# A change to a kernel

A Trainium2 kernel in Tile for eight cores. Each change is traced through the code before it is run; then its result is given, and at the end why.

## The inputs

From the reference program:

~~~python
kernel_name = 'mk_adaln_attn_ffn_d1_seqx_r4_66250a'
~~~

The reference program's inputs, by name, type and shape, before any split over the cores:

~~~text
x: bfloat16 [32, 256, 256]
cond_8: bfloat16 [32, 8]
L0_cond_W_base: bfloat16 [256, 256]
L0_cond_b_base: bfloat16 [256]
L0_cond_As: bfloat16 [8, 16, 256]
L0_cond_Bs: bfloat16 [8, 256, 16]
L0_attn_Wq: bfloat16 [256, 256]
L0_attn_Wk: bfloat16 [256, 256]
L0_attn_Wv: bfloat16 [256, 256]
L0_attn_Wb: bfloat16 [16, 256]
L0_attn_Wo: bfloat16 [256, 256]
L0_attn_conv_q: bfloat16 [256, 4]
L0_attn_conv_k: bfloat16 [256, 4]
L0_attn_conv_v: bfloat16 [256, 4]
L0_attn_o_norm_w: bfloat16 [16]
L0_cond2_weight: bfloat16 [8, 256, 256]
L0_cond2_mask: bfloat16 [256, 256]
L0_cond2_bias: bfloat16 [256]
L0_ffn_W_fc: bfloat16 [1024, 256]
L0_ffn_W_proj: bfloat16 [256, 1024]
~~~

## The kernel

This version passes the check below. Parts that the changes do not touch are left out, as marked.

~~~python
import numpy as np
import concourse.bass as bass
import concourse.tile as tile
from concourse import mybir
from concourse.replica_groups import PhysicalAddress, get_dma_mask_from_physical, logical_to_physical_core_id
F32 = mybir.dt.float32
BF = mybir.dt.bfloat16
ACT = mybir.ActivationFunctionType
ALU = mybir.AluOpType
AX = mybir.AxisListType
def input_shard_spec():
    ax = ("core_a", "core_b", "hbm")
    return {"x": (ax, None, None), "cond_8": (ax, None)}
def _lif_count(y):
    mem, n = 0.0, 0
    for _ in range(5):
# ... lines 17 to 19 left out
def _lif_thresholds():
    res = []
    for c in range(1, 6):
        lo, hi = 0.0, 4.0
        for _ in range(80):
            mid = 0.5 * (lo + hi)
            if _lif_count(mid) >= c:
                hi = mid
            else:
# ... lines 29 to 34 stand in the diff
    ones = (p[:, None] // 16 == p[None, :] // 16).astype(np.float64)
    ist = (p[:, None] % 16 == np.arange(16)[None, :]).astype(np.float64)
    tri = (np.arange(16)[None, :] >= p[:, None] % 16).astype(np.float64)
# ... lines 38 to 45 stand in the diff
    src = arm.pa
    dst_phys = logical_to_physical_core_id(base % 128, arm.node_id_4, trn_type="TRN2")
    dst = PhysicalAddress.from_phys(dst_phys, node_id=arm.node_id_4)
    return dst.pnc, dst.rid, get_dma_mask_from_physical(src.phys, dst_phys)
def _route_from(arm, base, r):
    a = logical_to_physical_core_id(base % 128 + r, arm.node_id_4, trn_type="TRN2")
    b = logical_to_physical_core_id(base % 128, arm.node_id_4, trn_type="TRN2")
    return get_dma_mask_from_physical(a, b)
def kernel(tc, ins, outs):
    nc = tc.nc
    NG, NB = 2, 2
    NN = 2 * NB
    out = outs[0]
    V, S, P, T, D = nc.vector, nc.scalar, nc.gpsimd, nc.tensor, nc.sync
    table = nc.inline_tensor(_const_table(), name="consts_tbl")
    from contextlib import ExitStack
# ... lines 62 to 79 stand in the diff
        D.dma_start(xn[:, 0:4, :], xsrc[:, 0:4, :])
        early0 = cp.tile([128, 8192], BF, name="early0", tag="exB1")
        early1 = cp.tile([128, 8192], BF, name="early1", tag="exC1")
        offs = [0, 0]
        def carve(which, n):
            o = offs[which]
            offs[which] += n
# ... lines 87 to 95 left out
        S.dma_start(as_n, ins["L0_cond_As"][:, :, :].flatten_outer_dims())
# ... lines 97 to 123 left out
        wfc_n = ld_rows("L0_ffn_W_fc", D, 1024)
        wpj_n = ld_rows("L0_ffn_W_proj", D, 256)
        def zeroed(tag):
            t = cp.tile([128, 64, 128], BF, name="ex" + tag, tag="ex" + tag)
            P.memset(t[:].rearrange("p a b -> p (a b)").bitcast(F32), 0.0)
            return t
        exA0 = zeroed("A0")
        with nc.allow_non_contiguous_dma("small parameter loads"):
            P.dma_start(y_bc[:], ins["cond_8"][:, :].flatten().unsqueeze(0).to_broadcast([128, 32]))
            P.dma_start(bias2[:], ins["L0_cond2_bias"][:].rearrange("(n p) -> p n", p=128))
            P.dma_start(onw[:], ins["L0_attn_o_norm_w"][:].unsqueeze(1))
        kqis = []
        for gi in range(NG):
            t = gp.tile([128, 3, 2, NB, 256], BF, name="kqi", tag=f"kqi{gi}")
            P.tensor_copy(t[:, 1].rearrange("p n b (i s) -> p (n b i) s", s=16), ist.unsqueeze(1).to_broadcast([128, 64, 16]))
            kqis.append(t)
        exA = [exA0, zeroed("A1")]
# ... lines 141 to 152 stand in the diff
        V.tensor_copy(bb32, bbase[:])
        def transposes(dst_view, blocks, scale=None, act=False):
            for i0 in range(0, len(blocks), 8):
                bl = blocks[i0:i0 + 8]
                pt = ps.tile([128, 8, 128], BF, name="tp", tag="mm")
                for j, a in enumerate(bl):
                    T.transpose(pt[:, j, :], a, ident)
                if act and scale is None:
                    S.copy(dst_view(i0, i0 + len(bl)), pt[:, 0:len(bl), :])
                elif scale is None:
                    V.tensor_copy(dst_view(i0, i0 + len(bl)), pt[:, 0:len(bl), :])
                else:
                    V.tensor_scalar(dst_view(i0, i0 + len(bl)), pt[:, 0:len(bl), :], scale, None, op0=ALU.mult)
        xT = cp.tile([128, 2, 4, 256], BF, name="xT")
        def do_xT(gi):
            for ct in range(2):
                pt = ps.tile([128, 4, 128], BF, name="tp", tag="mm")
                for j in range(4):
                    T.transpose(pt[:, j, :], xn[:, gi * 4 + j, ct * 128:(ct + 1) * 128], ident)
                V.tensor_copy(xT[:, ct, gi * 2:gi * 2 + 2, :].rearrange("p b l -> p (b l)"), pt[:].rearrange("p a b -> p (a b)"))
        def wT(name, nat, nrow, ncol, scale=None, act=False):
            t = cp.tile([128, ncol // 128, nrow], BF, name=name)
            R, C = nrow // 128, ncol // 128
            flat = t[:].rearrange("p c (r q) -> p (c r) q", q=128)
            transposes(lambda a, b: flat[:, a:b, :], [nat[:, r, c * 128:(c + 1) * 128] for c in range(C) for r in range(R)], scale, act)
            return t
        do_xT(0)
        asT = wT("asT", as_n.unsqueeze(1), 128, 256)
        wbT = wT("wbT", wb_n, 256, 256)
# ... lines 182 to 188 stand in the diff
            t = cp.tile([128, 2, 4, 256], BF, name=f"wtap{j}", tag=f"wtap{j}")
            for ot in range(2):
                for ct in range(2):
                    pb = bank()
                    T.matmul(pb[:], nat[:, ot, ct * 128:(ct + 1) * 128], dg[:, ot].rearrange("p k o -> p (k o)"), start=True, stop=True)
                    if ct:
                        S.copy(t[:, ct, :, ot * 128:(ot + 1) * 128], pb[:].rearrange("p (k o) -> p k o", k=4))
                    else:
                        V.tensor_copy(t[:, ct, :, ot * 128:(ot + 1) * 128], pb[:].rearrange("p (k o) -> p k o", k=4))
            wtap[j] = t
        make_tap(1, wk_n)
        wbetaT = cp.tile([128, 2, 16], BF, name="wbetaT")
        pt = ps.tile([128, 2, 16], BF, name="tp", tag="mm")
        for ct in range(2):
            T.transpose(pt[:, ct, :], wbeta_n[:, ct * 128:(ct + 1) * 128], cst[0:16, 0:16])
        V.tensor_copy(wbetaT[:], pt[:])
        w = {}
        def late_weights():
            V.tensor_copy(b232, bias2[:])
            po_ = bank("po_")
            T.matmul(po_[:, 0:1], rep16, onw[:], start=True, stop=True)
            V.tensor_copy(onw32, po_[:, 0:1])
            dy = carve(1, 4096).rearrange("p (g b o) -> p g b o", g=8, b=4)
            yv = y_bc[:].rearrange("p (b g) -> p b g", g=8)
            for g in range(8):
                P.tensor_tensor(dy[:, g], yv[:, :, g].unsqueeze(2).to_broadcast([128, 4, 128]),
                                ident.unsqueeze(1).to_broadcast([128, 4, 128]), op=ALU.mult)
            w["maskT"] = wT("maskT", mask_n, 256, 256, act=True)
            yield
            w["wfcT"] = wT("wfcT", wfc_n, 1024, 256, act=True)
            yield
            w["wpjT"] = wT("wpjT", wpj_n, 256, 1024, act=True)
            yield
            wbot = cp.tile([128, 2, 4, 256], BF, name="wbot")
            w["wbot"] = wbot
            for tt in range(2):
                for ot in range(2):
                    pb = bank()
                    for g in range(8):
                        T.matmul(pb[:], w2_n[:, g, ot, tt * 128:(tt + 1) * 128], dy[:, g].rearrange("p b o -> p (b o)"), start=(g == 0), stop=(g == 7))
                    wr = gp.tile([128, 512], F32, name="wr", tag="ln", bufs=2)
                    S.copy(wr[:], pb[:])
                    P.tensor_tensor(wbot[:, tt, :, ot * 128:(ot + 1) * 128], wr[:].rearrange("p (b o) -> p b o", b=4),
# ... lines 232 to 237 stand in the diff
            b0 = gi * NB
            pm = bank()
            for ct in range(2):
                T.matmul(pm[:], asT[:, ct, :], xT[:, ct, b0:b0 + NB, :].rearrange("p b l -> p (b l)"), start=(ct == 0), stop=(ct == 1))
            ms = gp.tile([128, NB, 256], BF, name="ms", tag=f"s11{gi}")
            for b in range(NB):
                S.activation(ms[:, b, :], pm[:, b * 256:(b + 1) * 256], ACT.Copy, scale=cond2x[:, b0 + b:b0 + b + 1])
            hT = gp.tile([128, 2, NB, 259], BF, name="hT", tag=f"s3{gi}")
            V.memset(hT[:, :, :, 0:3], 0.0)
            for ot in range(2):
                ph = bank()
                for ct in range(2):
                    T.matmul(ph[:], wbT[:, ct, ot * 128:(ot + 1) * 128], xT[:, ct, b0:b0 + NB, :].rearrange("p b l -> p (b l)"), start=(ct == 0), stop=False)
                T.matmul(ph[:], bsT[:, 0, ot * 128:(ot + 1) * 128], ms[:].rearrange("p b l -> p (b l)"), start=False, stop=True)
                V.tensor_scalar(hT[:, ot, :, 3:259], ph[:].rearrange("p (b l) -> p b l", b=NB), bb32[:, ot:ot + 1], None, op0=ALU.add)
# ... lines 253 to 294 stand in the diff
            n = 0
            for ct in range(2):
                for k in range(4):
                    T.matmul(pc[:], wtap[j][:, ct, k, ht * 128:(ht + 1) * 128], g["hT"][:, ct, :, k:k + 256], start=(n == 0), stop=(n == 7))
                    n += 1
            S.activation(dst, pc[:].rearrange("p (b l) -> p b l", b=NB), ACT.Silu)
        def stage_vv(gi):
            g = st[gi]
            vT = gp.tile([128, 2, NB, 256], BF, name="vT", tag=f"s3v{gi}" if False else f"s4{gi}")
            for ht in range(2):
                conv(g, 2, ht, vT[:, ht])
            P.tensor_tensor(vT[:].rearrange("p n b l -> p (n b l)"), vT[:].rearrange("p n b l -> p (n b l)"), g["rb"][:].rearrange("p n b l -> p (n b l)"), op=ALU.mult)
            g["vT"] = vT
        def stage_qq(gi):
            g = st[gi]
# ... lines 310 to 322 stand in the diff
            for h in range(8):
                sl = slice(16 * h, 16 * h + 16)
                D.dma_start(dst[sl, g0:g1, sl], sv[sl, g0:g1])
        def expand_v(dst, src, g0, g1):
            n = g1 - g0
            V.tensor_tensor(dst[:, g0:g1, :].rearrange("p g (h x) -> p g h x", x=16),
                            src.rearrange("p (g x) -> p g x", x=16)[:, g0:g1].unsqueeze(2).to_broadcast([128, n, 8, 16]),
                            ones16.rearrange("p (h x) -> p h x", x=16).unsqueeze(1).to_broadcast([128, n, 8, 16]), op=ALU.mult)
        def kf(gi, a):
            return st[gi]["kqi"][:, a].rearrange("p n b l -> p (n b l)")
        def stage_e1(gi):
            g = st[gi]
            expand(exA[gi], kf(gi, 0))
        def stage_g(gi):
            g = st[gi]
# ... lines 338 to 344 stand in the diff
                    for n in range(NN):
                        grp = n * 16 + i4 * 4 + i
                        o0 = (i * NN + n) * 32
                        T.matmul(pg[:, o0:o0 + 32], A[:, grp, :], kall[:, 0:2, grp * 16:grp * 16 + 16], start=True, stop=True)
                pf = pg[:].rearrange("p (g a t) -> p g a t", a=2, t=16)
                sl = slice(i4 * 4, i4 * 4 + 4)
                if gi == 0:
                    V.tensor_scalar(gc[:, sl].rearrange("p i n t -> p (i n) t"), pf[:, :, 0, :], -1.0, None, op0=ALU.mult)
                else:
                    S.mul(gc[:, sl].rearrange("p i n t -> p (i n) t"), pf[:, :, 0, :], -1.0)
                S.copy(kc[:, sl].rearrange("p i n t -> p (i n) t"), pf[:, :, 1, :])
            g["kc"] = kc
            gii = gp.tile([128, 16, NN, 16], BF, name="gii", tag=f"s7{gi}")
            dg_ = dp.tile([8, 16, 16, 64], BF, name="dg_", tag="dg_")
            D.dma_start(dg_[:].rearrange("h s i x -> (h s) (i x)"), gc[:].rearrange("p i n t -> p (i n t)"))
            for h in range(8):
                D.dma_start(gii[16 * h:16 * h + 16].rearrange("i s n t -> i s (n t)"), dg_[h].rearrange("s i x -> i s x"))
            g["gii"] = gii
        def stage_qk(gi):
            g = st[gi]
            A = exA[gi]
            qf = kf(gi, 2)
            qc = gp.tile([128, 16, NN, 16], BF, name="qc", tag=f"s5{gi}")
            for half in range(2):
                pg = bank()
                for q in range(32):
                    grp = (q % NN) * 16 + half * 8 + q // NN
                    T.matmul(pg[:, q * 16:q * 16 + 16], A[:, grp, :], qf[:, grp * 16:grp * 16 + 16], start=True, stop=True)
                V.tensor_tensor(qc[:, half * 8:half * 8 + 8].rearrange("p i n t -> p (i n) t"), pg[:].rearrange("p (g t) -> p g t", t=16), tri.unsqueeze(1).to_broadcast([128, 32, 16]), op=ALU.mult)
            g["qc"] = qc
        def stage_e2(gi):
            g = st[gi]
            if exps[gi] is None:
                exps[gi] = [zeroed("B1"), zeroed("C1")]
            B, C = exps[gi]
            expand(B, g["vT"][:].rearrange("p n b l -> p (n b l)"))
        def stage_e3(gi):
            expand(exps[gi][1], st[gi]["kc"][:].rearrange("p i n t -> p (i n t)"))
# ... lines 383 to 389 stand in the diff
                    i, n = half * 8 + q // NN, q % NN
# ... lines 391 to 397 stand in the diff
            P.tensor_copy(tt[:], eye16.unsqueeze(2).to_broadcast([128, 16, NN, 16]))
            for t in range(1, 16):
                pr = gp.tile([128, 15 * NN * 15], BF, name="pr", tag="pr")
                pv = pr[:, 0:t * NN * t].rearrange("p (j n s) -> p j n s", j=t, n=NN)
                V.tensor_tensor(pv, an[:, t, :, 0:t].unsqueeze(1).to_broadcast([128, t, NN, t]), tt[:, 0:t, :, 0:t], op=ALU.mult)
# ... lines 403 to 408 stand in the diff
                D.dma_start(dt_[h].rearrange("s i x -> i s x"), tt[16 * h:16 * h + 16].rearrange("i s n t -> i s (n t)"))
            D.dma_start(tcp[:].rearrange("p i n t -> p (i n t)"), dt_[:].rearrange("h s i x -> (h s) (i x)"))
            B = exps[gi][0]
            for h in range(8):
                sl = slice(16 * h, 16 * h + 16)
                D.dma_start(B[sl, :, sl], dt_[h].rearrange("s i (n t) -> s (i n) t", t=16))
            g["tcp"] = tcp
        def stage_w(gi):
            g = st[gi]
            B, C = exps[gi]
            tcp, vc = g["tcp"], g["vc"]
            wc = gp.tile([128, 16, NN, 16], BF, name="wc", tag=f"s1{gi}")
            for half in range(2):
                pw = bank()
                for q in range(32):
                    i, n = half * 8 + q // NN, q % NN
                    T.matmul(pw[:, q * 16:q * 16 + 16], C[:, i * NN + n, :], tcp[:, i, n, :], start=True, stop=True)
                if gi == 0:
                    S.mul(wc[:, half * 8:half * 8 + 8].rearrange("p i n t -> p (i n t)"), pw[:], -1.0)
                else:
                    V.tensor_scalar(wc[:, half * 8:half * 8 + 8].rearrange("p i n t -> p (i n t)"), pw[:], -1.0, None, op0=ALU.mult)
            expand(exA[gi], wc[:].rearrange("p i n t -> p (i n t)"))
            yield
            u0 = gp.tile([128, 16, NN, 16], BF, name="u0", tag=f"s12{gi}")
            for half in range(2):
                pw = bank()
                for q in range(32):
                    i, n = half * 8 + q // NN, q % NN
                    T.matmul(pw[:, q * 16:q * 16 + 16], B[:, i * NN + n, :], vc[:, i, n, :], start=True, stop=True)
                if gi == 0:
                    S.copy(u0[:, half * 8:half * 8 + 8].rearrange("p i n t -> p (i n t)"), pw[:])
                else:
                    V.tensor_copy(u0[:, half * 8:half * 8 + 8].rearrange("p i n t -> p (i n t)"), pw[:])
            g["u0"] = u0
        def stage_scan(gi):
            g = st[gi]
            A = exA[gi]
            B, C = exps[gi]
            cut = CUT * NN
            u0 = g["u0"]
            uc = gp.tile([128, 16, NN, 16], BF, name="uc", tag=f"s7{gi}")
# ... lines 450 to 467 stand in the diff
                    ui = u0[:, 0]
                if i < 15:
# ... lines 470 to 478 stand in the diff
                    expand(C, uc[:].rearrange("p i n t -> p (i n t)"), 0, cut)
        def stage_tail(gi):
            g = st[gi]
            B, C = exps[gi]
            expand_v(B, g["sc"][:].rearrange("p i n t -> p (i n t)"), CUT * NN, 64)
            expand_v(C, g["uc"][:].rearrange("p i n t -> p (i n t)"), CUT * NN, 64)
        def stage_out(gi, w):
            g = st[gi]
            A, E = exps[gi]
# ... lines 488 to 494 stand in the diff
                    n = ht * NB + b
                    for i in range(16):
                        o0 = b * 256 + i * 16
# ... lines 498 to 523 stand in the diff
            for ct in range(2):
                px = bank()
                for ht in range(2):
# ... lines 527 to 541 stand in the diff
            for ot in range(2):
                ph = bank()
                for b in range(NB):
                    for tt in range(2):
                        T.matmul(ph[:, b * 256:(b + 1) * 256], wbot[:, tt, b0 + b, ot * 128:(ot + 1) * 128], x2T[:, tt, b, :], start=(tt == 0), stop=(tt == 1))
                S.activation(h2[:, ot].rearrange("p b l -> p (b l)"), ph[:], ACT.Identity, bias=b232[:, ot:ot + 1])
                yield
            hfa = [cp.tile([128, 4, 512], BF, name="hf", tag=f"wtap{q}") for q in range(2)]
            hf = lambda f: hfa[f // 4][:, f % 4, :]
            for f in range(8):
                pf = bank()
                for ct in range(2):
                    T.matmul(pf[:], w["wfcT"][:, ct, f * 128:(f + 1) * 128], h2[:, ct].rearrange("p b l -> p (b l)"), start=(ct == 0), stop=(ct == 1))
                r = gp.tile([128, 512], BF, name="r", tag="sq", bufs=2)
                S.activation(r[:], pf[:], ACT.Relu)
# ... lines 557 to 563 stand in the diff
                    j = j2 * 2 + jj
# ... lines 565 to 595 stand in the diff
                pass
        def weave(main, side, n):
# ... lines 598 to 654 stand in the diff
~~~

## The check

Each version is built for the chip and then run in the instruction-level simulator with its race detector on. The run must end, and the outputs must be finite and agree with the reference within bounds. A version can fail by a data race, a semaphore race, a deadlock, NaN or inf, wrong values, a read of memory that it has not written, or a refusal by the build. The simulator fills memory that was never written with NaN and refuses most reads of bytes that still belong to an earlier tile. Tile gives a tile its slot at its first write; tiles of one tag take their slots in the order in which the code first writes them, while other ready work may be reordered; a deadlock over slots is found when the kernel is built.

## Change 1, to the kernel above

~~~diff
--- before.py
+++ after.py
@@ -29,6 +29,10 @@
                 lo = mid
         res.append(hi)
     return res
+def _sign_bias(th):
+    t = np.float32(th)
+    up = t if t > th else np.nextafter(t, np.float32(np.inf))
+    return -float(np.float32(2.0) * up - np.spacing(t))
 def _const_table():
     p = np.arange(128)
     ident = np.eye(128)
@@ -38,8 +42,9 @@
     eye16 = np.broadcast_to(np.eye(16).reshape(1, 256), (128, 256))
     sel = (np.arange(128)[None, :] // 16 == p[:, None]).astype(np.float64)
     sel16 = (np.arange(256)[None, :] // 16 == p[:, None]).astype(np.float64)
+    ind = np.concatenate([(p[:, None] // 16 + 8 * j == np.arange(16)[None, :]) for j in range(2)], axis=1).astype(np.float64)
     rep = (np.arange(128)[None, :] % 16 == p[:, None]).astype(np.float64)
-    return np.concatenate([ident, ones, ist, tri, eye16, sel, rep, sel16], axis=1).astype(np.float32)
+    return np.concatenate([ident, ones, ist, tri, eye16, sel, rep, sel16, ind, 5.0 * ident, 0.5 * ident], axis=1).astype(np.float32)
 NARM = 512
 CUT = 10
 def _route(arm, base):
@@ -62,18 +67,18 @@
     with ExitStack() as es:
         cp = es.enter_context(tc.sbuf_pool(name="cp", bufs=1))
         gp = es.enter_context(tc.sbuf_pool(name="gp", bufs=1))
-        ps = es.enter_context(tc.psum_pool(name="ps", bufs=4))
-        pu = es.enter_context(tc.psum_pool(name="pu", bufs=2))
-        pst = es.enter_context(tc.psum_pool(name="pst", bufs=1))
+        ps = es.enter_context(tc.psum_pool(name="ps", bufs=8))
         dp = es.enter_context(tc.tile_pool(name="dp", bufs=2, space=bass.MemorySpace.DRAM if hasattr(bass, "MemorySpace") else bass.MemoryType.DRAM))
         def bank(name="mm", dt=F32, w=512):
             return ps.tile([128, w], dt, name=name, tag="mm")
-        cst = cp.tile([128, 1056], BF, name="cst")
+        cst = cp.tile([128, 1344], BF, name="cst")
         P.dma_start(cst[:], table[:, :])
         ident, ones16 = cst[:, 0:128], cst[:, 128:256]
         ist, tri = cst[:, 256:272], cst[:, 272:288]
         sel8, rep16 = cst[0:8, 544:672], cst[0:16, 672:800]
         sel16 = cst[0:16, 800:1056]
+        ind = cst[:, 1056:1088].rearrange("p (a h) -> p a h", a=2)
+        ident5, identh = cst[:, 1088:1216], cst[:, 1216:1344]
         eye16 = cst[:, 288:544].rearrange("p (j t) -> p j t", j=16)
         xn = cp.tile([128, 8, 256], BF, name="xn")
         xsrc = ins["x"][:, :, :].rearrange("b (l p) c -> p (b l) c", p=128)
@@ -141,12 +146,13 @@
         exps = [[zeroed("B0"), zeroed("C0")], None]
         small = cp.tile([128, 16], F32, name="small")
         cond2x, bb32, b232, onw32 = small[:, 0:4], small[:, 4:6], small[:, 6:8], small[:, 8:9]
-        tiny = small[:, 9:10]
-        half_, nfloor, floor_ = small[:, 10:11], small[:, 11:12], small[:, 12:13]
-        V.memset(tiny, 1e-18)
+        half_, p2 = small[:, 9:10], small[:, 10:11]
+        thb = small[:, 11:16]
         V.memset(half_, 0.50000006)
-        V.memset(nfloor, -1.6e-17 * 16.0)
-        V.memset(floor_, 1.6e-17)
+        V.memset(p2, 0.2)
+        lif = _lif_thresholds()
+        for k in range(5):
+            V.memset(thb[:, k:k + 1], _sign_bias(lif[k]))
         pc_ = bank("pc_")
         T.matmul(pc_[:, 0:4], sel8, cond_n[:], start=True, stop=True)
         V.tensor_scalar(cond2x, pc_[:, 0:4], 2.0, None, op0=ALU.mult)
@@ -182,7 +188,7 @@
         bsT = wT("bsT", bs_n.rearrange("p n e r -> p n (e r)"), 256, 128)
         wtap = {}
         def make_tap(j, nat):
-            dg = gp.tile([128, 2, 4, 128], BF, name=f"dg{j}", tag=f"s{(9, 12, 9)[j]}{(0, 0, 1)[j]}")
+            dg = gp.tile([128, 2, 4, 128], BF, name=f"dg{j}", tag=("s120", "s121", "s80")[j])
             V.tensor_tensor(dg[:].rearrange("p a k o -> p (a k) o"),
                             cv[:, j].rearrange("p a k -> p (a k)").unsqueeze(2).to_broadcast([128, 8, 128]),
                             ident.unsqueeze(1).to_broadcast([128, 8, 128]), op=ALU.mult)
@@ -232,6 +238,9 @@
                                     w["maskT"][:, tt, ot * 128:(ot + 1) * 128].unsqueeze(1).to_broadcast([128, 4, 128]), op=ALU.mult)
                     yield
             w["woT"] = wT("woT", wo_n, 256, 256, scale=onw32)
+            wo5 = cp.tile([128, 2, 256], BF, name="wo5")
+            P.tensor_scalar(wo5[:], w["woT"][:], 5.0, None, op0=ALU.mult)
+            w["wo5"] = wo5
         st = [dict() for _ in range(NG)]
         def stage_qkv(gi):
             g = st[gi]
@@ -253,42 +262,36 @@
             pbt = bank()
             for ct in range(2):
                 T.matmul(pbt[0:16, :], wbetaT[:, ct, :], hT[:, ct, :, 3:259], start=(ct == 0), stop=(ct == 1))
-            th = gp.tile([16, 512], F32, name="th", tag="th", bufs=1)
+            th = gp.tile([16, 512], F32, name="th", tag="ln", bufs=2)
             S.activation(th[:], pbt[0:16, :], ACT.Tanh, scale=0.5)
             kqi = kqis[gi]
             g["kqi"], g["hT"] = kqi, hT
             ku = gp.tile([128, 2, NB, 256], BF, name="ku", tag=f"s1{gi}")
             for ht in range(2):
                 conv(g, 1, ht, ku[:, ht])
-            pks = []
+            pk = bank()
             for ht in range(2):
                 k2 = gp.tile([128, 512], BF, name="k2", tag="sq", bufs=2)
                 V.tensor_tensor(k2[:], ku[:, ht].rearrange("p b l -> p (b l)"), ku[:, ht].rearrange("p b l -> p (b l)"), op=ALU.mult)
-                pk = bank()
-                T.matmul(pk[:], ones16, k2[:], start=True, stop=True)
-                pks.append(pk)
+                T.matmul(pk[0:16, :], ind[:, ht, :], k2[:], start=(ht == 0), stop=(ht == 1))
             yield
+            ss = gp.tile([16, 512], F32, name="ss", tag="ln", bufs=2)
+            V.tensor_scalar(ss[:], pk[0:16, :], 1e-12, None, op0=ALU.max)
             S.activation(th[:], th[:], ACT.Ln, scale=0.5, bias=half_[0:16, :])
-            lns = []
-            for ht in range(2):
-                ln = gp.tile([128, 512], F32, name="ln", tag="ln", bufs=2)
-                S.activation(ln[:], pks[ht][:], ACT.Ln, bias=tiny)
-                lns.append(ln)
-            sb = gp.tile([16, 512], BF, name="sb", tag="sb", bufs=1)
-            S.activation(sb[:], th[:], ACT.Exp, scale=0.5)
-            rns = []
-            for ht in range(2):
-                rn = gp.tile([128, 512], BF, name="rn", tag="rn", bufs=2)
-                S.activation(rn[:], lns[ht][:], ACT.Exp, scale=-0.5)
-                rns.append(rn)
-            rb = gp.tile([128, 2, NB, 256], BF, name="rb", tag=f"s2{gi}")
+            S.activation(ss[:], ss[:], ACT.Ln)
+            V.tensor_tensor(ss[:], ss[:], th[:], op=ALU.subtract)
+            sb = gp.tile([16, 2, 512], BF, name="sb", tag="sb", bufs=1)
+            S.activation(sb[:, 1, :], ss[:], ACT.Exp, scale=-0.5)
+            S.activation(sb[:, 0, :], th[:], ACT.Exp, scale=0.5)
+            rb = gp.tile([128, 2, NB, 256], BF, name="rb", tag=f"s5{gi}")
             for ht in range(2):
                 pb = bank()
-                T.matmul(pb[:], sel16[:, ht * 128:(ht + 1) * 128], sb[:], start=True, stop=True)
-                kh = gp.tile([128, 512], BF, name="kh", tag="oc", bufs=2)
-                V.scalar_tensor_tensor(kh[:], rns[ht][:], 1e6, ku[:, ht].rearrange("p b l -> p (b l)"), op0=ALU.min, op1=ALU.mult)
+                T.matmul(pb[:], sel16[:, ht * 128:(ht + 1) * 128], sb[:, 1, :], start=True, stop=True)
+                V.tensor_tensor(kqi[:, 0, ht].rearrange("p b l -> p (b l)"), pb[:], ku[:, ht].rearrange("p b l -> p (b l)"), op=ALU.mult)
+            for ht in range(2):
+                pb = bank()
+                T.matmul(pb[:], sel16[:, ht * 128:(ht + 1) * 128], sb[:, 0, :], start=True, stop=True)
                 S.copy(rb[:, ht].rearrange("p b l -> p (b l)"), pb[:])
-                V.tensor_tensor(kqi[:, 0, ht].rearrange("p b l -> p (b l)"), kh[:], rb[:, ht].rearrange("p b l -> p (b l)"), op=ALU.mult)
             g["rb"] = rb
         def conv(g, j, ht, dst):
             pc = bank()
@@ -310,13 +313,13 @@
             kqi = g["kqi"]
             for ht in range(2):
                 conv(g, 0, ht, kqi[:, 2, ht])
-            eps = gp.tile([128, 2, 512], BF, name="eps", tag=f"s6{gi}")
+            eps = gp.tile([16, 512], F32, name="eps", tag=f"s6{gi}")
+            pq = bank()
             for ht in range(2):
                 q2 = gp.tile([128, 512], BF, name="q2", tag="sq", bufs=2)
                 P.tensor_tensor(q2[:], kqi[:, 2, ht].rearrange("p b l -> p (b l)"), kqi[:, 2, ht].rearrange("p b l -> p (b l)"), op=ALU.mult)
-                pq = bank()
-                T.matmul(pq[:], ones16, q2[:], start=True, stop=True)
-                S.activation(eps[:, ht, :], pq[:], ACT.Relu, scale=16e-6 * 16.0, bias=nfloor)
+                T.matmul(pq[0:16, :], ind[:, ht, :], q2[:], start=(ht == 0), stop=(ht == 1))
+            V.tensor_scalar(eps[:], pq[0:16, :], 16e-6 * 16.0, 1.6e-17 * 16.0, op0=ALU.mult, op1=ALU.max)
             g["eps"] = eps
         def expand(dst, src, g0=0, g1=64):
             sv = src.rearrange("p (g x) -> p g x", x=16)
@@ -338,7 +341,7 @@
             A = exA[gi]
             kall = g["kqi"][:].rearrange("p a n b l -> p a (n b l)")
             gc = gp.tile([128, 16, NN, 16], BF, name="gc", tag=f"s1{gi}")
-            kc = gp.tile([128, 16, NN, 16], BF, name="kc", tag=f"s2{gi}")
+            kc = gp.tile([128, 16, NN, 16], BF, name="kc", tag=f"s10{gi}")
             for i4 in range(4):
                 pg = bank()
                 for i in range(4):
@@ -383,7 +386,7 @@
         def stage_v(gi):
             g = st[gi]
             B, C = exps[gi]
-            vc = gp.tile([128, 16, NN, 16], BF, name="vc", tag=f"s3{gi}")
+            vc = gp.tile([128, 16, NN, 16], BF, name="vc", tag=f"s10{gi}")
             for half in range(2):
                 pv_ = bank()
                 for q in range(32):
@@ -391,7 +394,7 @@
                     T.matmul(pv_[:, q * 16:q * 16 + 16], B[:, n * 16 + i, :], ist, start=True, stop=True)
                 S.copy(vc[:, half * 8:half * 8 + 8].rearrange("p i n t -> p (i n t)"), pv_[:])
             g["vc"] = vc
-        def stage_sub(gi):
+        def stage_sub_a(gi):
             g = st[gi]
             an = g["gii"]
             tt = gp.tile([128, 16, NN, 16], BF, name="tt", tag=f"s9{gi}")
@@ -403,6 +406,10 @@
                 with nc.allow_low_precision("bf16 inverse entries"):
                     V.tensor_reduce(tt[:, 0:t, :, t], pv, axis=AX.X, op=ALU.add)
                 yield
+            g["tt"] = tt
+        def stage_sub_b(gi):
+            g = st[gi]
+            tt = g["tt"]
             tcp = gp.tile([128, 16, NN, 16], BF, name="tcp", tag=f"s4{gi}")
             dt_ = dp.tile([8, 16, 16, 64], BF, name="dt_", tag="dt_")
             for h in range(8):
@@ -450,18 +457,18 @@
             sc = gp.tile([128, 16, NN, 16], BF, name="sc", tag=f"s8{gi}")
             P.memset(sc[:, 0], 0.0)
             g["uc"], g["sc"] = uc, sc
-            pS = pst.tile([128, NN * 16], F32, name="pS", tag=f"pS{gi}")
+            pS = bank("pS")[:, 0:NN * 16]
             for i in range(16):
                 if i:
-                    pU = pu.tile([128, NN * 16], F32, name="pU", tag="pU")
+                    pU = bank("pU")[:, 0:NN * 16]
                     uf = u0[:, i].rearrange("p n t -> p (n t)")
                     for n in range(NN):
                         T.matmul(pU[:, n * 16:n * 16 + 16], A[:, i * NN + n, :], sc[:, i, n, :], start=(gi != 0 or n == 0), stop=(gi != 0), skip_group_check=(gi == 0))
                     if gi == 0:
-                        T.matmul(pU[:], ident, uf, start=False, stop=True, skip_group_check=True)
-                        S.copy(uc[:, i].rearrange("p n t -> p (n t)"), pU[:])
+                        T.matmul(pU, ident, uf, start=False, stop=True, skip_group_check=True)
+                        S.copy(uc[:, i].rearrange("p n t -> p (n t)"), pU)
                     else:
-                        V.tensor_tensor(uc[:, i].rearrange("p n t -> p (n t)"), pU[:], uf, op=ALU.add)
+                        V.tensor_tensor(uc[:, i].rearrange("p n t -> p (n t)"), pU, uf, op=ALU.add)
                     ui = uc[:, i]
                 else:
                     P.tensor_copy(uc[:, 0], u0[:, 0])
@@ -470,9 +477,9 @@
                     for n in range(NN):
                         T.matmul(pS[:, n * 16:n * 16 + 16], C[:, i * NN + n, :], ui[:, n, :], start=(i == 0 and n == 0), stop=(i == 14), skip_group_check=True)
                     if gi == 0:
-                        S.copy(sc[:, i + 1].rearrange("p n t -> p (n t)"), pS[:])
+                        S.copy(sc[:, i + 1].rearrange("p n t -> p (n t)"), pS)
                     else:
-                        V.tensor_copy(sc[:, i + 1].rearrange("p n t -> p (n t)"), pS[:])
+                        V.tensor_copy(sc[:, i + 1].rearrange("p n t -> p (n t)"), pS)
                 yield
                 if i == CUT - 1:
                     expand(B, sc[:].rearrange("p i n t -> p (i n t)"), 0, cut)
@@ -488,7 +495,8 @@
             kqi, qc, eps = g["kqi"], g["qc"], g["eps"]
             b0 = gi * NB
             onT = gp.tile([128, 2, 512], BF, name="onT", tag=f"s9{gi}")
-            ocs, pms = [], []
+            ocs = []
+            pm = bank()
             for ht in range(2):
                 po = bank()
                 for b in range(NB):
@@ -498,26 +506,21 @@
                         T.matmul(po[:, o0:o0 + 16], E[:, i * NN + n, :], qc[:, i, n, :], start=True, stop=(i == 0))
                         if i:
                             T.matmul(po[:, o0:o0 + 16], A[:, i * NN + n, :], kqi[:, 2, ht, b, i * 16:i * 16 + 16], start=False, stop=True)
-                    yield
                 oc = gp.tile([128, 512], BF, name="oc", tag="oc", bufs=2)
                 V.tensor_copy(oc[:], po[:])
                 o2 = gp.tile([128, 512], BF, name="o2", tag="sq", bufs=2)
                 S.activation(o2[:], po[:], ACT.Square)
-                pm = bank()
-                T.matmul(pm[:], ones16, o2[:], start=True, stop=False)
-                T.matmul(pm[:], ident, eps[:, ht, :], start=False, stop=True)
+                T.matmul(pm[0:16, :], ind[:, ht, :], o2[:], start=(ht == 0), stop=(ht == 1))
                 ocs.append(oc)
-                pms.append(pm)
-                yield
-            lns = []
-            for ht in range(2):
-                ln = gp.tile([128, 512], F32, name="ln", tag="ln", bufs=2)
-                S.activation(ln[:], pms[ht][:], ACT.Ln, scale=1.0 / 16.0, bias=floor_)
-                lns.append(ln)
-            for ht in range(2):
-                rn = gp.tile([128, 512], BF, name="rn", tag="rn", bufs=2)
-                S.activation(rn[:], lns[ht][:], ACT.Exp, scale=-0.5)
-                V.tensor_tensor(onT[:, ht, :], ocs[ht][:], rn[:], op=ALU.mult)
+            ss = gp.tile([16, 512], F32, name="ss", tag="ln", bufs=2)
+            V.tensor_tensor(ss[:], pm[0:16, :], eps[:], op=ALU.add)
+            S.activation(ss[:], ss[:], ACT.Ln, scale=1.0 / 16.0)
+            sb = gp.tile([16, 2, 512], BF, name="sb", tag="sb", bufs=1)
+            S.activation(sb[:, 0, :], ss[:], ACT.Exp, scale=-0.5)
+            for ht in range(2):
+                pb = bank()
+                T.matmul(pb[:], sel16[:, ht * 128:(ht + 1) * 128], sb[:, 0, :], start=True, stop=True)
+                V.tensor_tensor(onT[:, ht, :], pb[:], ocs[ht][:], op=ALU.mult)
             yield
             x2T = gp.tile([128, 2, NB, 256], BF, name="x2T", tag=f"s11{gi}")
             woT = w["woT"]
@@ -527,15 +530,6 @@
                     T.matmul(px[:], woT[:, ht, ct * 128:(ct + 1) * 128], onT[:, ht, :], start=(ht == 0), stop=False)
                 T.matmul(px[:], ident, xT[:, ct, b0:b0 + NB, :].rearrange("p b l -> p (b l)"), start=False, stop=True)
                 S.copy(x2T[:, ct].rearrange("p b l -> p (b l)"), px[:])
-                yield
-            xa = gp.tile([128, 4, 256], BF, name="xa", tag=f"s4{gi}")
-            for j2 in range(2):
-                px = bank()
-                for jj in range(2):
-                    j = j2 * 2 + jj
-                    for ht in range(2):
-                        T.matmul(px[:, jj * 256:(jj + 1) * 256], onT[:, ht, j * 128:(j + 1) * 128], woT[:, ht, :], start=(ht == 0), stop=(ht == 1))
-                V.tensor_tensor(xa[:, j2 * 2:j2 * 2 + 2, :].rearrange("p a c -> p (a c)"), px[:], xn[:, gi * 4 + j2 * 2:gi * 4 + j2 * 2 + 2, :].rearrange("p a c -> p (a c)"), op=ALU.add)
                 yield
             h2 = gp.tile([128, 2, NB, 256], BF, name="h2", tag=f"s12{gi}")
             wbot = w["wbot"]
@@ -557,7 +551,7 @@
                 V.tensor_tensor(hf(f), r[:], r[:], op=ALU.mult)
                 yield
             ob = gp.tile([128, 4, 256], BF, name="ob", tag=f"s5{gi}")
-            th = _lif_thresholds()
+            g["ob"] = ob
             for j2 in range(2):
                 py = bank()
                 for jj in range(2):
@@ -565,31 +559,43 @@
                     for f in range(8):
                         T.matmul(py[:, jj * 256:(jj + 1) * 256], hf(f)[:, j * 128:(j + 1) * 128], w["wpjT"][:, f, :], start=(f == 0), stop=(f == 7))
                     yield
-                acc = gp.tile([128, 512], BF, name="acc", tag="oc", bufs=2)
-                V.tensor_scalar(acc[:], py[:], th[0], None, op0=ALU.is_gt)
-                for k in range(1, 5):
-                    acc2 = gp.tile([128, 512], BF, name="acc", tag="oc", bufs=2)
-                    V.scalar_tensor_tensor(acc2[:], py[:], th[k], acc[:], op0=ALU.is_gt, op1=ALU.add)
-                    acc = acc2
-                V.scalar_tensor_tensor(ob[:, j2 * 2:j2 * 2 + 2, :].rearrange("p a c -> p (a c)"), acc[:], 0.2,
-                                       xa[:, j2 * 2:j2 * 2 + 2, :].rearrange("p a c -> p (a c)"), op0=ALU.mult, op1=ALU.add)
+                pa = bank()
+                for jj in range(2):
+                    j = j2 * 2 + jj
+                    sl = slice(jj * 256, (jj + 1) * 256)
+                    for ht in range(2):
+                        T.matmul(pa[:, sl], onT[:, ht, j * 128:(j + 1) * 128], w["wo5"][:, ht, :], start=(jj == 0 and ht == 0), stop=False, skip_group_check=True)
+                T.matmul(pa[:], ident5, xn[:, gi * 4 + j2 * 2:gi * 4 + j2 * 2 + 2, :].rearrange("p a c -> p (a c)"), start=False, stop=False, skip_group_check=True)
+                for k in range(5):
+                    mk = gp.tile([128, 512], BF, name="mk", tag="mk", bufs=3)
+                    if k in (1, 3):
+                        S.activation(mk[:], py[:], ACT.Sign, scale=2.0, bias=thb[:, k:k + 1])
+                        T.matmul(pa[:], identh, mk[:], start=False, stop=False, skip_group_check=True)
+                    else:
+                        V.tensor_scalar(mk[:], py[:], lif[k], None, op0=ALU.is_gt)
+                        T.matmul(pa[:], ident, mk[:], start=False, stop=(k == 4), skip_group_check=True)
+                S.activation(ob[:, j2 * 2:j2 * 2 + 2, :].rearrange("p a c -> p (a c)"), pa[:], ACT.Identity, scale=0.2, bias=p2)
+                g["half"] = j2
+                yield
             g["ob"] = ob
         ov = out[:, :, :].rearrange("(r b) (l p) c -> p r (b l) c", r=8, p=128)
-        def send(cc, gi):
+        def send(cc, gi, hf_):
             ob, land = st[gi]["ob"], lands[gi]
-            D.dma_start(ov[:, 0, gi * 4:gi * 4 + 4, :], ob[:])
+            a0, a1 = hf_ * 2, hf_ * 2 + 2
+            sem = cc.sems[gi * 2 + hf_]
+            D.dma_start(ov[:, 0, gi * 4 + a0:gi * 4 + a1, :], ob[:, a0:a1])
             for arm in tc.SwitchCoreId([mybir.EngineType.Pool], n=NARM):
                 rank = arm.logical % 8
                 base = arm.logical - rank
                 if rank:
                     pid_, rid_, mask = _route(arm, base)
-                    cc.remote_dma(land[:, rank - 1].rearrange("p a c -> p (a c)"), ob[:].rearrange("p a c -> p (a c)"),
-                                  remote_sem=cc.sems[gi], pid=pid_, routing_id=rid_, dma_engine_mask=mask)
+                    cc.remote_dma(land[:, rank - 1, a0:a1].rearrange("p a c -> p (a c)"), ob[:, a0:a1].rearrange("p a c -> p (a c)"),
+                                  remote_sem=sem, pid=pid_, routing_id=rid_, dma_engine_mask=mask)
                 else:
-                    if gi == 0:
+                    if gi == 0 and hf_ == 0:
                         cc.wait_entry_barrier(synchronizes=[t[:] for t in lands])
-                    cc.wait_inc(cc.sems[gi], sum(bin(_route_from(arm, base, r)).count("1") for r in range(1, 8)), acquire=[land[:]])
-                    for a in range(4):
+                    cc.wait_inc(sem, sum(bin(_route_from(arm, base, r)).count("1") for r in range(1, 8)), acquire=[land[:, :, a0:a1]])
+                    for a in range(a0, a1):
                         P.dma_start(ov[:, 1:8, gi * 4 + a, :], land[:, :, a, :])
         def run(gen):
             for _ in gen:
@@ -598,57 +604,45 @@
             for _ in main:
                 for _ in range(n):
                     next(side, None)
-        def steps(gen, n):
-            for _ in range(n):
-                next(gen, None)
         q0, q1 = stage_qkv(0), stage_qkv(1)
         next(q0)
+        do_xT(1)
         run(q0)
         stage_e1(0)
-        do_xT(1)
         next(q1)
         make_tap(2, wv_n)
+        run(q1)
+        stage_g(0)
+        stage_e1(1)
         stage_vv(0)
-        stage_g(0)
-        run(q1)
-        stage_e1(1)
+        stage_e2(0)
+        stage_e3(0)
+        stage_g(1)
+        run(stage_sub_a(0))
+        stage_vv(1)
         make_tap(0, wq_n)
-        lw = late_weights()
-        stage_e2(0)
-        stage_vv(1)
+        stage_v(0)
+        stage_sub_b(0)
         stage_qq(0)
-        stage_g(1)
-        stage_e3(0)
-        sub0, sub1 = stage_sub(0), stage_sub(1)
-        steps(lw, 3)
-        for _ in range(5):
-            next(sub0)
-            next(lw, None)
-        stage_v(0)
-        run(sub0)
-        run(lw)
-        stage_qq(1)
         stage_qk(0)
-        stage_qk(1)
+        run(late_weights())
         stage_e2(1)
         stage_e3(1)
         stage_v(1)
-        wg = stage_w(0)
-        next(wg)
-        steps(sub1, 6)
-        run(wg)
-        weave(stage_scan(0), sub1, 1)
-        run(sub1)
-        wg = stage_w(1)
-        next(wg)
-        run(wg)
+        run(stage_sub_a(1))
+        stage_qq(1)
+        stage_qk(1)
+        run(stage_w(0))
+        run(stage_scan(0))
+        stage_sub_b(1)
+        run(stage_w(1))
+        run(stage_scan(1))
         stage_tail(0)
-        out0 = stage_out(0, w)
-        weave(stage_scan(1), out0, 1)
         stage_tail(1)
-        run(out0)
         lands = [cp.tile([128, 7, 4, 256], BF, name="land", tag=f"exA{gi}") for gi in range(NG)]
-        with tc.collective(replica_groups=[list(range(8))], shared_outs=[t[:] for t in lands], sems=NG) as cc:
-            send(cc, 0)
-            run(stage_out(1, w))
-            send(cc, 1)
+        with tc.collective(replica_groups=[list(range(8))], shared_outs=[t[:] for t in lands], sems=2 * NG) as cc:
+            for gi in range(NG):
+                o = stage_out(gi, w)
+                for _ in o:
+                    if "half" in st[gi]:
+                        send(cc, gi, st[gi].pop("half"))
~~~

### Trace

1. Hunks in order.
 - `_sign_bias` is new. The table gains `ind` (32 columns), `5.0 * ident` and `0.5 * ident`.
 - The three PSUM pools become one, `ps`, with tag `mm` and eight slots. `cst` grows to 1344 columns.
 - `small` columns 9 to 15 become `half_`, `p2` and `thb`.
 - The `dg` tags become s120, s121 and s80.
 - `wo5` is added.
 - `stage_qkv` does its norms on 16 head rows. `th` and `ss` use tag `ln`, `sb` becomes [16,2,512], and `rb` moves to s5.
 - `eps` becomes [16,512] F32. `kc` and `vc` move to s10{gi}.
 - `stage_sub` splits into `_a` and `_b`. The scan banks come from `mm`.
 - `stage_out` reduces per head, drops `xa`, and sums the masks in `pa` through the tensor engine.
 - `send` works by halves on four semaphores. The stage order is rewritten.

2. Do the table columns meet the slices? 128+128+16+16+256 = 544. `sel` ends at 672, `rep` at 800, `sel16` at 1056, `ind` at 1088, `ident5` at 1216 and `identh` at 1344. All slices agree. Column j*16+h of `ind` is one where p//16 + 8j = h, so `ind[:, 0]` fills heads 0 to 7 and `ind[:, 1]` heads 8 to 15. `sel16` sends head c//16 back to column c.

3. PSUM: eight slots of 2 KiB are exactly the eight banks, and every tile is at most 512 F32. Can slots run out in a cycle? `pk` stays live across a yield while `do_xT(1)` or `make_tap(2)` run. `pS` stays live over a scan beside the `pU` tiles. In `stage_out`, `pm` lives beside two `po`, and `pa` beside `py`. No more than a few of the eight are held.

4. Accumulation bits. `pk` opens with `start=(ht == 0)` on 16 partitions and closes at ht=1; only `pk[0:16, :]` is read. `pm` does the same, with `po` in another bank in between. For `pa`, the first matmul (jj=0, ht=0) has start and clears the bank's bits. jj=0, ht=1 adds. jj=1, ht=0 finds clear bits in columns 256 to 511 and overwrites, which the Trainium skill states for a matmul without `first_mm`. `ident5` and the five mask matmuls then add over all 512. `pS` at i=0 works the same way over its four n. No other group starts in these banks while they live.

5. Arithmetic of the key norm. `th` becomes ln(sigmoid), `ss` becomes ln(max(sum,1e-12)) minus that, and Exp at -0.5 gives sqrt(beta)/norm. Slot 1 of `sb` is broadcast and multiplied with `ku`; slot 0 gives `rb` = sqrt(beta). This equals the old product, and the old clip at 1e6 matches the 1e-12 floor. Ln's argument stays positive: at tanh = -1 the bias 0.50000006 leaves about 6e-8.

6. Output norm: `eps` is max(256e-6*sum, 16*1.6e-17). `pm + eps`, scaled by 1/16, goes through Ln and Exp. The sum is positive, so no NaN. Each such vector instruction has one PSUM input and one SBUF input, which is legal.

7. LIF sum. Masks 0, 2 and 4 are 0 or 1; masks 1 and 3 are Sign times 0.5, that is, mask minus 0.5. So `pa` = 5(x + attention) + count - 1, and 0.2*pa + 0.2 is right. Is `_sign_bias` exact? 2*up minus one spacing of t needs an extra bit, so it rounds to a neighbour. At worst, Sign returns 0 when y equals one particular float. That changes an isolated element by 0.1 at most, and only on exact equality; not a credible failure. `wo5` adds a bf16 rounding, but the old bf16 `xa` rounding is gone.

8. Tags, gi=0.
 - s10 (that is, s1): `ku`, `gc`, `wc`, each read out before the next. The string "s100" from s10{gi} is distinct.
 - s100: `kc` is last read in `stage_e3(0)`, and `vc` is written in `stage_v(0)` after it.
 - s50: `rb` is read by `stage_vv(0)`, then come `qc` and `ob`.
 - s40: `vT` is read by `stage_e2(0)`, then `tcp`.
 - s80: `dg2`, then `sc`. s120: `dg0`, `u0`, `h2`.
 For gi=1, `stage_e2(1)` precedes `stage_sub_b(1)`, `stage_e3(1)` precedes `stage_v(1)`, and `stage_vv(1)` precedes `stage_qk(1)`. `ln` with two slots goes th0, ss0, th1, ss1, then `wr`; th0 is last read by the `sb` Exp of q0, so no cycle forms.

9. Early buffers: B1 and C1 share slots with `early0` and `early1`, which hold natural weights and `dy`. `run(late_weights())` and all three `make_tap` calls are traced before `stage_e2(1)` zeroes them. The carved contents themselves are partly left out.

10. Expanded buffers. `stage_v(0)` reads B before `stage_sub_b(0)` overwrites its diagonal. `stage_qk` reads exA before `stage_w` overwrites it, for both halves. `stage_sub_b` has no yield, so the plain call runs it. `g["tt"]` is set because `stage_sub_a` is run to its end. In the scan at i=9, groups 0 to 39 of C have been read; the tail writes 40 to 63 afterwards from `uc` and `sc`, which are still in their slots.

11. Space. The removed tags s2 (4096), `rn` (2048) and `th` (2048) total 8192. Added are s10x 4096, `cst` 576, `wo5` 1024, `mk` 3072 and `sb` 1024, 9792 in all: net +1600 bytes. The visible total:
 - expanded buffers 98304; `cst` 2688; `xn`, `xT` 8192; `wtap` 12288; transposed weights 17472; `small` 64;
 - `kqi` 12288; ten s-pairs 40960 and the s3 pair about 4160;
 - `pr` about 1824, `ln` 4096, `sq` 2048, `oc` 2048, `mk` 3072, `sb` 2048.
 This is 211552 against about 212992. The small parameter tiles, in lines left out, must fit in about 1400 bytes; `y_bc` takes at most 128. Tight, but the printed lines show no overflow.

12. Sends. `half` is set after the `ob` half is written, before the yield, and popped by the loop, so `send` runs with (0,0), (0,1), (1,0), (1,1). Semaphore index gi*2+hf_ is 0 to 3, with `sems=2 * NG`. Each semaphore gets only the increments of one half, and the wait sums the same mask bits, so no foreign increment can meet it. Remote slices `land[:, rank - 1, a0:a1]` are disjoint, and the root copies `range(a0, a1)`, exactly the acquired part.

13. Does the earlier collective endanger land? `lands` take the exA slots, last read in `stage_scan`; `stage_out` uses `A, E = exps[gi]`, not exA. The entry barrier names both lands and runs once, at the first send. The root's Pool blocks in `wait_inc`, but no Pool instruction in `stage_out` is needed by the others, so no cycle.

14. Shared reads of `py` by VectorE and ScalarE hit one bank; Tile orders same-bank pairs of two engines. `mk` with three slots follows code order, each freed by its matmul.

15. Weighing: no certain fault was found. The riskiest new access is the half-wise landing read, closed by `cc.wait_inc(sem, ..., acquire=[land[:, :, a0:a1]])`. The remaining risk is SBUF room in the left-out lines, then the builder's handling of four semaphores. The forecast is a pass.

Verdict before the run: it passes the check (chance of passing: 77 in 100).

### Result

The version passed the check.

## Why change 1 passed

A near version deadlocked:

~~~text
concourse.bass_interp.DeadlockException: Deadlock detected!
Tile land_1949 (needed by I-1952, InstRemoteDMABroadcastHostgenTriggerAnt from kernel.py::643) is waiting for a slot of tag 'exA0' of pool 'cp' (bufs=1); all of that tag's slots are held by exA0_144.
Tile land_1950 (needed by I-1952, InstRemoteDMABroadcastHostgenTriggerAnt from kernel.py::643) is waiting for a slot of tag 'exA1' of pool 'cp' (bufs=1); all of that tag's slots are held by exA1_153.
Tile vc_708 (needed by I-742, InstTensorCopy from kernel.py::395) is waiting for a slot of tag 's30' of pool 'gp' (bufs=1); all of that tag's slots are held by hT_227.
[cut]
~~~

From that version to this one:

~~~diff
--- before.py
+++ after.py
@@ -189,5 +189,5 @@
         wtap = {}
         def make_tap(j, nat):
-            dg = gp.tile([128, 2, 4, 128], BF, name=f"dg{j}", tag=f"s{(9, 12, 9)[j]}{(0, 0, 1)[j]}")
+            dg = gp.tile([128, 2, 4, 128], BF, name=f"dg{j}", tag=("s120", "s121", "s80")[j])
             V.tensor_tensor(dg[:].rearrange("p a k o -> p (a k) o"),
                             cv[:, j].rearrange("p a k -> p (a k)").unsqueeze(2).to_broadcast([128, 8, 128]),
@@ -284,5 +284,5 @@
             S.activation(sb[:, 1, :], ss[:], ACT.Exp, scale=-0.5)
             S.activation(sb[:, 0, :], th[:], ACT.Exp, scale=0.5)
-            rb = gp.tile([128, 2, NB, 256], BF, name="rb", tag=f"s2{gi}")
+            rb = gp.tile([128, 2, NB, 256], BF, name="rb", tag=f"s5{gi}")
             for ht in range(2):
                 pb = bank()
@@ -342,5 +342,5 @@
             kall = g["kqi"][:].rearrange("p a n b l -> p a (n b l)")
             gc = gp.tile([128, 16, NN, 16], BF, name="gc", tag=f"s1{gi}")
-            kc = gp.tile([128, 16, NN, 16], BF, name="kc", tag=f"s2{gi}")
+            kc = gp.tile([128, 16, NN, 16], BF, name="kc", tag=f"s10{gi}")
             for i4 in range(4):
                 pg = bank()
@@ -387,5 +387,5 @@
             g = st[gi]
             B, C = exps[gi]
-            vc = gp.tile([128, 16, NN, 16], BF, name="vc", tag=f"s3{gi}")
+            vc = gp.tile([128, 16, NN, 16], BF, name="vc", tag=f"s10{gi}")
             for half in range(2):
                 pv_ = bank()
@@ -624,4 +624,6 @@
         stage_v(0)
         stage_sub_b(0)
+        stage_qq(0)
+        stage_qk(0)
         run(late_weights())
         stage_e2(1)
@@ -629,12 +631,10 @@
         stage_v(1)
         run(stage_sub_a(1))
+        stage_qq(1)
+        stage_qk(1)
         run(stage_w(0))
         run(stage_scan(0))
         stage_sub_b(1)
         run(stage_w(1))
-        stage_qq(0)
-        stage_qk(0)
-        stage_qq(1)
-        stage_qk(1)
         run(stage_scan(1))
         stage_tail(0)
~~~

The near version broke at the slot of `vc`. In this version `tag=f"s10{gi}"` makes `vc` follow only `kc`. The last reader of `kc` is `stage_e3`, which comes before `stage_v` for both gi, so the slot is free in time.

The near version kept `vc` on `s3{gi}`, behind `hT`. It also ran `stage_qq(0)`, the last reader of `hT` through `conv`, only after `run(stage_w(1))`. Its message says `vc_708` waits for 's30', held by `hT_227`.

The rest of the cycle is likely, since the message is cut. In `stage_w(0)` the `u0` matmuls read `vc`, so their `pw` bank cannot be written first. The later `bank()` in `conv` of `stage_qq(0)` has the same tag `mm`, and tiles of one tag are first written in code order. So `hT` is never released. The two `land` waits on 'exA0' and 'exA1' follow from the stalled chain.

Here `stage_qq(0)` also comes before `run(stage_w(0))`. In the kernel before the change, `vc` stood on `s3` too, but `stage_qq` for each gi preceded its `stage_v`. The rule about slots and tag order comes from the check's text.

On a chip. No chip run of this version is shown, and a pass in the simulator leaves that open.

The trace in hindsight. The forecast was right. Step 8 decided it: "s100: `kc` is last read in `stage_e3(0)`, and `vc` is written in `stage_v(0)` after it". It did not examine `hT` against `stage_qq`, so in the trace only the new tag closed the near version's risk. In the code the new order works against it too: `stage_qq` for each gi comes before the first bank that depends on `vc`.

Step 13 is false in "The root's Pool blocks in `wait_inc`": by default that call executes nothing and holds no engine. Later accesses to the acquired landing slice wait, here the `P.dma_start` reads.

The sums of step 11 recount to 9792, +1600 and 211552. Its doubt about room in left-out lines is settled by the pass, as is step 15's about four semaphores. Step 9 also leaned on left-out carving.

To carry over. When stages are reordered while tiles share single-slot tags, check for each new tile that the last reader of the slot's former tile does not itself need a bank that comes, in tag order, after a bank depending on the new tile.
